# A change to a kernel

A Trainium2 kernel in raw Bass. Each change is traced through the code before it is run; then its result is given, and at the end why.

## The inputs

From the reference program:

~~~python
kernel_name = 'mk_seq_postln_d1_jaxref_r4_5884d6'
~~~

The reference program's inputs, by name, type and shape:

~~~text
L0_attn_x: float32 [4, 2048, 256]
L0_attn_W_in: float32 [256, 1024]
L0_attn_conv_w: float32 [512, 4]
L0_attn_conv_b: float32 [512]
L0_attn_W_x: float32 [512, 48]
L0_attn_W_dt: float32 [16, 512]
L0_attn_b_dt: float32 [512]
L0_attn_A_log: float32 [512, 16]
L0_attn_D: float32 [512]
L0_attn_W_out: float32 [512, 256]
L0_ffn_w_gate: int32 [768, 256]
L0_ffn_w_up: int32 [768, 256]
L0_ffn_w_down: int32 [256, 768]
~~~

## The kernel

This version passes the check below. Parts that the changes do not touch are left out, as marked.

~~~python
from contextlib import ExitStack
import numpy as np
import concourse.bass as bass
from concourse import mybir
F32 = mybir.dt.float32
F32R = mybir.dt.float32r
F16 = mybir.dt.float16
I32 = mybir.dt.int32
ALU = mybir.AluOpType
ACT = mybir.ActivationFunctionType
P = 128
T = 512
TT = T // P
KCONV = 4
HALO = KCONV - 1
LN_EPS = 1e-5
W_SCALE = 1.0 / 127.0
EXP_SET = "natural_log_exp_and_others"
SILU_SET = "silu_and_others"
FILL_AT = {"xin0": (-1, -1), "xin1": (-1, 0), "xin2": (1, 1), "xin3": (4, 4), "yt0": (4,), "yt1": (6,), "yt2": (7,),
           "yt3": (7,), "conv0": (8,), "o0": (12, 12, 12, 13), "conv1": (14,), "o1": (17, 17, 17, 17),
           "o2": (17, 17, 17, 17), "o3": (18, 18, 18, 19), "conv2": (19,), "res0": (21, 21), "conv3": (22,),
           "res1": (24, 25), "res2": (25, 25), "res3": (26, 26), "x1t0": (31,), "x1t1": (31,), "gate0": (34, 34),
           "gate1": (34, 35), "gate2": (37, 37), "gate3": (38, 38), "gate4": (38, 38), "gate5": (38, 38),
           "dtb": (40, 41, 42, 43), "up0": (43, 43), "dt0": (45,), "ct": (46,), "up1": (46, 46), "dt1": (46,),
           "up2": (48, 49), "dt2": (49,), "up3": (50, 50), "up4": (52, 52), "up5": (52, 52), "dt3": (52,),
# ... lines 27 to 29 left out
FRONT = ("xin", "conv", "res", "dtb", "ct", "dt")
# ... lines 31 to 33 left out
F_AT = {name: n for n, name in enumerate(F_FILLS)}
K_AT = {name: n for n, name in enumerate(K_FILLS)}
FILL_BANKS, HT_BANKS = 2, 2
REST = 3
TURN_AT, ADD_AT, WEIGH_AT, BACK_AT = (4, 4, 5, 6), (5, 6, 7), (6,), (9,)
GT = 3
READ_AT = {"conv0": 12, "conv1": 18, "conv2": 22, "conv3": 26, "ct": 48, "down0": 57, "down1": 60, "down2": 60,
           "down3": 62, "dt0": 48, "dt1": 50, "dt2": 52, "dt3": 57, "dtb": 45, "gate0": 37, "gate1": 37, "gate2": 39,
           "gate3": 40, "gate4": 41, "gate5": 41, "o0": 15, "o1": 18, "o2": 18, "o3": 21, "res0": 25, "res1": 27,
           "res2": 29, "res3": 29, "up0": 45, "up1": 48, "up2": 50, "up3": 51, "up4": 52, "up5": 52, "x1t0": 32,
           "x1t1": 33, "xin0": 3, "xin1": 3, "xin2": 5, "xin3": 6, "yt0": 5, "yt1": 6, "yt2": 8, "yt3": 8}
# ... lines 45 to 52 stand in the diff
assert len(FIRST_FILLS) % FIRST_BANKS == 0
STORE_AT = max(BEAT["norm"][1] + 1 - 64, 0)
AHEAD = 2
SILUS = sorted(BEAT[name] for name in ("silu uz", "silu gate"))
SAVE_AT = 3
assert all(b - a > AHEAD + 1 for a, b in zip(SILUS, SILUS[1:]))
def due(names, beat):
    return [name for name in names if READ_AT[name] == beat]
# ... lines 61 to 65 left out
def in_steps(at, beat, first, last):
    return not (first if beat < at else last)
def tiles_due(kind, beat):
    return [n for n, at in enumerate(BEAT[kind]) if at == beat]
def mamba_swiglu(nc, x, x_t, w_in, conv_w, conv_b, w_x, w_dt, b_dt, a_log, d_skip, w_out, w_gate_t, w_up_t,
                 w_down_t, out):
    rows, DM = x.shape
    DI = w_out.shape[0]
    NS = a_log.shape[1]
    R = w_dt.shape[0]
    HID = w_down_t.shape[0]
    SEQ = 2048
    NCH = rows // T
    PER_SEQ = SEQ // T
    KK, DB, HB = DM // P, DI // P, HID // P
# ... lines 81 to 83 left out
    PIECE = 2
# ... lines 85 to 88 left out
    XB, XC = 32, 64
    XD = P
# ... lines 91 to 97 left out
    with ExitStack() as ctx:
# ... lines 99 to 102 left out
        def sem(name):
            return ctx.enter_context(nc.semaphore(name))
# ... lines 105 to 109 left out
        wg_s = sb("wg_s", [P, KK, HID], F32R)
        wu_s = sb("wu_s", [P, KK, HID], F32R)
        wd_s = sb("wd_s", [P, HB, DM])
        convw_s = sb("convw_s", [P, DB, GROUPS])
        convb_s = sb("convb_s", [P, DB])
# ... lines 115 to 118 left out
        ident = sb("ident", [P, P])
        eps_s = sb("eps_s", [P, 1])
        xt_s = sb("xt_s", [P, KK, T])
        xin = sb("xin", [P, DB, HALO + T + HALO])
# ... lines 123 to 126 left out
        du = sb("du", [P, 2, DB, T])
        xd = sb("xd", [XD, T])
        ct = sb("ct", [P, 2, TT, NS])
        brep = sb("brep", [P, 2, PIECE, T])
# ... lines 131 to 134 left out
        acc = sb("acc", [P, 2, REST, DI])
        gt = sb("gt", [P, GT, DI])
        kb = sb("kb", [P, HB, T])
        xr = sb("xr", [P, 2, TT, DM])
        x1t = sb("x1t", [P, 2, KK, T], F32R)
        row_sum, neg_mean, sq = sb("row_sum", [P, 2, TT]), sb("neg_mean", [P, TT]), sb("sq", [P, TT])
        rstd = sb("rstd", [P, TT])
        nmr = sb("nmr", [P, TT])
        da = [bank(f"da{n}") for n in range(2)]
# ... lines 144 to 147 left out
        win_loaded, res_loaded = sem("win_loaded"), sem("res_loaded")
        conv_loaded, w_loaded = sem("conv_loaded"), sem("w_loaded")
        small_loaded = sem("small_loaded")
        ones_set, wdt_zero = sem("ones_set"), sem("wdt_zero")
        ident_zero, ident_ready, tiles_set = sem("ident_zero"), sem("ident_ready"), sem("tiles_set")
        taps_ready, a_exp, a_ready, w_ready = sem("taps_ready"), sem("a_exp"), sem("a_ready"), sem("w_ready")
        da_ready, dbu_ready, h_ready = sem("da_ready"), sem("dbu_ready"), sem("h_ready")
        ht_ready, acc_begun, acc_done = sem("ht_ready"), sem("acc_begun"), sem("acc_done")
        first_turned, gt_ready, gt_back, first_done = (sem(name) for name in
                                                       ("first_turned", "gt_ready", "gt_back", "first_done"))
        carry_saved, zeros_set = sem("carry_saved"), sem("zeros_set")
        first_loaded = [sem(f"first_loaded{m}") for m in range(DB)]
# ... lines 160 to 165 stand in the diff
        b_loaded = [sem(f"b_loaded{n}") for n in range(2)]
        xr_loaded = [sem(f"xr_loaded{n}") for n in range(2)]
        kp_ready, skip_done = sem("kp_ready"), sem("skip_done")
        y_ready, res1_done = sem("y_ready"), sem("res1_done")
        high_cut, high_ready, low_ready = sem("high_cut"), sem("high_ready"), sem("low_ready")
        gate_raw, gate_ready, hid_ready = sem("gate_raw"), sem("gate_ready"), sem("hid_ready")
        res2_done, mean_ready, sq_done = sem("res2_done"), sem("mean_ready"), sem("sq_done")
        rstd_step, nmr_ready, x1_ready = sem("rstd_step"), sem("nmr_ready"), sem("x1_ready")
# ... lines 174 to 180 stand in the diff
        def xt_place(c):
            return kb[:, 0:KK, :] if isinstance(c, int) and c == 1 else xt_s[:, :, :]
        def tap_rows(c, m, rows):
            if isinstance(c, int) and c == 0 and m:
                return (h[rows, 0, :, 0:T], h[rows, 1, :, 0:T], dbu[rows, :, :])[m - 1]
            return xs[rows, :, :]
        def after(eng, semaphore, value):
            if not isinstance(value, int) or value > 0:
                eng.wait_ge(semaphore, value)
        def fill_bank(name):
            return fill_banks[FILLS.index(name) % FILL_BANKS]
        def front_bank(c, name):
            if isinstance(c, int) and c == 0:
                return (fill_banks + ht + [ht_first, y_first])[FIRST_AT[name] % FIRST_BANKS]
            return fill_bank(name)
        def front_filled(c, name):
            if isinstance(c, int) and c == 0:
                return FIRST_AT[name] + 1
            return c * NF + (F_AT[name] + 1)
        def ahead(beat):
            for start in SILUS:
                if start < beat <= start + AHEAD:
# ... lines 203 to 210 stand in the diff
            unit.tensor_tensor(d, d, du[:, par, m, :], ALU.add).then_inc(delta_ready, 1)
            eng.wait_ge(delta_ready, c * DB + m + 1)
            unit.tensor_tensor(du[:, par, m, :], d, u[:, par, m, :], ALU.mult).then_inc(du_ready, 1)
        def steps(step):
            for i in range(NCH):
                step(i, i % 2)
        @block.sync
        def _(sp):
            def load_xt(c):
                sp.dma_start(xt_place(c), xt_v[:, :, bass.ds(c * T, T)]).then_inc(xt_loaded, 16)
            def tokens(flat, start):
                return flat[bass.ds(start, T * DM)].rearrange("(t p d) -> p t d", p=P, t=TT)
            def load_x(c, par):
                sp.dma_start(xr[:, par, :, :], tokens(x_flat, c * (T * DM))).then_inc(xr_loaded[par], 16)
            def store(c, par):
                sp.wait_ge(o_ready, TT * (c + 1))
                sp.dma_start(tokens(out_flat, c * (T * DM)), xr[:, par, :, :]).then_inc(out_stored, 16)
            def shift_xin(c, m):
                if m == 0 or isinstance(c, int) and c == 0:
# ... lines 230 to 236 stand in the diff
                for half in range(2):
                    after(sp, b_loaded[half], 8 * NB * c)
                after(sp, xd_ready, 2 * c + 2)
                sp.dma_start(b_rows, xd[XB:XB + NS, :]).then_inc(b_written, 16)
            def spread_b(c, p, later=0):
                if p == 0:
                    after(sp, b_written, c * 16 + 16 * (later + 1))
                    if later:
                        after(sp, dbu_ready, (c * 8 + (NB - 1)) * (NH // 8))
                else:
                    after(sp, dbu_ready, c * NH + (later * NH + (p - 1) * PIECE * DB))
                sp.dma_start(brep[:, p % 2, :, :],
                             b_rows[p * PIECE:(p + 1) * PIECE, :].partition_broadcast(P))\
                    .then_inc(b_loaded[p % 2], 16)
            load_xt(0)
            w_in_v = w_in.rearrange("(k p) n -> p k n", p=P)
            sp.dma_start(win_s[:, :, 0:DI], w_in_v[:, :, 0:DI]).then_inc(win_loaded, 16)
            sp.dma_start(convw_s[:, :, :], conv_w.rearrange("p (m g) -> p m g", m=DB)).then_inc(conv_loaded, 16)
            sp.dma_start(convb_s[:, :], conv_b).then_inc(conv_loaded, 16)
            sp.dma_start(win_s[:, :, DI:2 * DI], w_in_v[:, :, DI:2 * DI]).then_inc(res_loaded, 16)
            w_x_v = w_x.rearrange("(m p) n -> p m n", p=P)
            sp.dma_start(wx_s[:, :, 0:R], w_x_v[:, :, 0:R]).then_inc(small_loaded, 16)
            sp.dma_start(wx_s[:, :, XB:XB + NS], w_x_v[:, :, R:R + NS]).then_inc(small_loaded, 16)
            sp.dma_start(wx_s[:, :, XC:XC + NS], w_x_v[:, :, R + NS:R + 2 * NS]).then_inc(small_loaded, 16)
            sp.wait_ge(wdt_zero, 1)
            sp.dma_start(wdt_s[0:R, :], w_dt).then_inc(small_loaded, 16)
            sp.dma_start(wdt_s[R:R + 1, :], b_dt.rearrange("(a n) -> a n", a=1)).then_inc(small_loaded, 16)
            sp.dma_start(a_s[:, :, :], a_log.rearrange("(m p) n -> p m n", p=P)).then_inc(small_loaded, 16)
# ... lines 265 to 279 stand in the diff
                + [(max(READ_AT[f"xin{m}"] - 1, FILL_AT[f"conv{m - 1}"][-1] + 1 if m else 0), ("xin", m))
                   for m in range(DB)]
                + [(STORE_AT, ("store", 0)), (STORE_AT + 6, ("load x", 0))]
                + [(max(FILL_AT["xin3"][-1], FILL_AT["res3"][-1]) + 1, ("xt", 0)),
                   (max(READ_AT["dtb"], PIECE * DB * (NB - 2) + 1), ("write b", 0))])]
            def step(i, par):
                first, last = [isinstance(i, int) and i == c for c in (0, NCH - 1)]
                for kind, n in SP_ORDER:
                    if kind == "b":
                        spread_b(i, n)
                    elif kind == "next b" and not last:
                        spread_b(i, n, 1)
                    elif kind == "xin" and not last:
                        shift_xin(i + 1, n)
                    elif kind == "write b" and not last:
                        write_b(i + 1)
                    elif kind == "store" and not (isinstance(i, int) and i < 2):
                        store(i - 2, par)
                    elif kind == "load x" and not (isinstance(i, int) and i < 2):
                        sp.wait_ge(out_stored, 16 * (i - 1))
                        load_x(i, par)
                    elif kind == "xt" and not (isinstance(i, int) and i + 2 >= NCH):
                        after(sp, fp_ready, (i + 1) * NF + max(F_AT[name] for name in ("xin3", "res3")) + 1)
# ... lines 303 to 305 left out
            for t in range(TT):
                sp.wait_ge(o_ready, TT * (NCH - 1) + t + 1)
                sp.dma_start(out[(NCH - 1) * T + t * P:(NCH - 1) * T + (t + 1) * P, :], xr[:, (NCH - 1) % 2, t, :])\
                    .then_inc(out_stored, 16)
            sp.wait_ge(xt_loaded, 16 * NCH)
            sp.wait_ge(out_stored, 16 * (NCH - 1) + 16 * TT)
            sp.wait_ge(b_written, 16 * NCH)
        @block.tensor
        def _(pe):
# ... lines 315 to 330 left out
            def wait_bank(i, name):
# ... lines 332 to 337 left out
                while True:
                    n -= FILL_BANKS
                    if n < 0:
                        n = max(k for k in range(len(FILLS)) if (k - n) % FILL_BANKS == 0)
                        back_by += 1
                        if isinstance(i, int) and i - back_by < -1:
# ... lines 344 to 346 left out
                    if isinstance(i, int) and not 0 <= i + later < NCH or not front and seen:
# ... lines 348 to 353 left out
            def in_proj(c, name, m, k):
# ... lines 355 to 357 left out
                mm = nc.tensor.matmul(front_bank(c, name)[:, :], win_s[:, k, m * P:(m + 1) * P], xt_place(c)[:, k, :],
                                      start=(k == 0), stop=(k == KK - 1))
                if k == KK - 1:
                    mm.then_inc(fp_ready, 1)
            def conv(c, name, m):
                if isinstance(c, int) and c == 0:
                    pe.wait_ge(first_loaded[m], 16 * KCONV)
                else:
                    if m + 1 < DB:
                        pe.wait_ge(xin_ready, c * (DB + 1) + (m + 3))
                    pe.wait_ge(xs_loaded, 16 * KCONV * DB * (c - 1) + 16 * KCONV * (m + 1))
                wait_bank(c - 1, name)
                for g in range(GROUPS):
                    mm = nc.tensor.matmul(front_bank(c, name)[g * GROUP:(g + 1) * GROUP, :], taps[:, m, g, :],
# ... lines 372 to 379 stand in the diff
                if m == DB - 1:
                    mm.then_inc(fp_ready, 1)
            def turn_c(c):
                pe.wait_ge(xd_ready, 2 * c + 2)
                wait_bank(c - 1, "ct")
                for t in range(TT):
                    mm = nc.tensor.transpose(front_bank(c, "ct")[:, t * NS:(t + 1) * NS],
                                             xd[XC:XC + NS, t * P:(t + 1) * P], ident[XC:XC + NS, XC:XC + NS])
                mm.then_inc(fp_ready, 1)
            def dt_proj(c, name, m):
                pe.wait_ge(xd_ready, 2 * c + 2)
                wait_bank(c - 1, name)
                nc.tensor.matmul(front_bank(c, name)[:, :], wdt_s[:, m * P:(m + 1) * P], xd[:, :],
                                 start=True, stop=True).then_inc(fp_ready, 1)
            def turn_sum(c, name, par, m):
                pe.wait_ge(acc_done, (c + 1) * NSUM)
                wait_bank(c + 1, name)
                for t in range(REST):
                    mm = nc.tensor.transpose(fill_bank(name)[:, t * P:(t + 1) * P],
                                             acc[:, par, t, m * P:(m + 1) * P], ident[:, :])
                mm.then_inc(kp_ready, 1)
            def out_proj(c, name, t, m):
# ... lines 402 to 404 left out
                mm = nc.tensor.matmul(fill_bank(name)[:, 0:DM], kb[:, m, t * P:(t + 1) * P], wout_s[:, m, :],
# ... lines 406 to 408 left out
            def turn_x1(c, name, par, k):
                pe.wait_ge(x1_ready, (c + 1) * TT)
# ... lines 411 to 415 left out
            def hidden(c, name, w, n, k):
                if k == 0:
                    pe.wait_ge(high_ready, (c + 1) * KK)
                    pe.wait_ge(low_ready, (c + 1) * KK)
# ... lines 420 to 470 left out
            def turn(bank, n, t):
                for m in range(DB):
                    mm = nc.tensor.transpose(bank[:, m * P:(m + 1) * P], h[:, n % 2, m, t * P:(t + 1) * P], ident[:, :])
                return mm
            def turn_first(i, n):
                pe.wait_ge(h_ready, i * NH + (n + 1) * DB)
                after(pe, gt_ready, i * NS + n)
                turn(ht_first, n, 0).then_inc(first_turned, 1)
            def turn_rest(i, n, t):
# ... lines 480 to 484 left out
                else:
                    after(pe, acc_done, i * NSUM + (before if before < 0 else before - REST) + 1)
                turn(ht[q % HT_BANKS], n, t).then_inc(ht_ready, 1)
            def turn_back(i, n):
                if n == 0:
                    after(pe, first_done, i * DB)
                pe.wait_ge(gt_ready, i * NS + n + 1)
                for m in range(DB):
                    mm = nc.tensor.matmul(y_first[:, m * P:(m + 1) * P], lhsT=gt[:, (i * NS + n) % GT, m * P:(m + 1) * P],
                                          rhs=ident[:, :], is_transpose=True, start=(n == 0 and m == 0),
                                          stop=(n == NS - 1 and m == DB - 1), skip_group_check=True)
                mm.then_inc(gt_back, 1)
            def turns(i, beat, first, last):
                for t, at in enumerate(TURN_AT):
                    due_now = state_due(at, i, beat)
                    if due_now is not None and in_steps(at, beat, first, last):
                        if t:
                            turn_rest(*due_now, t)
                        else:
                            turn_first(*due_now)
# ... lines 505 to 538 stand in the diff
                    if not (isinstance(i, int) and i + 2 >= NCH):
                        fill_ahead(i, beat)
            steps(step)
            for beat in range(NH):
                turns(NCH, beat, False, True)
                fill(NCH, (NCH - 1) % 2, beat, False, True)
        @block.scalar
        def _(act):
            def copy(dst, src):
                return nc.scalar.activation(dst, src, ACT.Copy)
            def front(c, par, beat):
                if beat == 0:
                    start = T + (HALO if c % PER_SEQ == 0 else 0)
                    after(act, xin_ready, c * (DB + 1))
                    copy(xin[:, :, 0:HALO], xin[:, :, start:start + HALO]).then_inc(xin_ready, 1)
                read_front(c, par, due(F_FILLS, beat))
            def read_front(c, par, names):
                for name in names:
                    m = int(name[-1]) if name[-1].isdigit() else 0
                    b = front_bank(c, name)
                    act.wait_ge(fp_ready, front_filled(c, name))
                    if name[:3] == "xin":
# ... lines 561 to 566 stand in the diff
                        after(act, skip_done, (c - 2) * DB + m + 1)
                        nc.scalar.activation(u[:, par, m, :], b[:, :], ACT.Identity,
                                             bias=convb_s[:, m:m + 1]).then_inc(conv_raw, 1)
                    elif name == "dtb":
                        after(act, b_written, 16 * c)
                        nc.scalar.activation(xd[:, :], b[0:XD, :], ACT.Identity, bias=ones_row[:, 0:1])\
                            .then_inc(xd_ready, 2)
                    elif name == "ct":
                        copy(ct[:, par, :, :], b[:, 0:TT * NS].rearrange("p (t n) -> p t n", n=NS))\
                            .then_inc(ct_ready, 1)
# ... lines 577 to 600 stand in the diff
                    act.wait_ge(nmr_ready, 2 * c + 1)
                elif isinstance(c, int):
                    after(act, nmr_ready, 2 * c)
                nc.scalar.activation(neg_mean[:, :], row_sum[:, which, :], ACT.Copy, scale=-1.0 / DM)\
                    .then_inc(mean_ready, 1)
            def reciprocal_std(c, par, which):
                if which:
                    act.wait_ge(x1_ready, TT * (c + 1))
                elif isinstance(c, int):
                    after(act, o_ready, TT * c)
                act.wait_ge(mean_ready, 2 * c + which + 1)
                for t in range(TT):
                    nc.scalar.activation(squares[:, t, :], xr[:, par, t, :], ACT.Square, bias=neg_mean[:, t:t + 1],
                                         accum_out=sq[:, t:t + 1]).then_inc(sq_done, 1)
                act.wait_ge(sq_done, TT * (2 * c + which + 1))
                nc.scalar.activation(rstd[:, :], sq[:, :], ACT.Ln, bias=eps_s[:, 0:1], scale=1.0 / DM)\
# ... lines 617 to 619 left out
            def normalise(c, par, which, done):
                act.wait_ge(nmr_ready, 2 * c + which + 1)
                for t in range(TT):
                    nc.scalar.activation(xr[:, par, t, :], xr[:, par, t, :], ACT.Identity, bias=nmr[:, t:t + 1],
                                         scale=rstd[:, t:t + 1]).then_inc(done, 1)
            def back(c, par, beat):
                alone = isinstance(c, int) and c == NCH - 1
                for name in due(K_FILLS, beat):
                    n = int(name[-1])
                    b = fill_bank(name)
                    if name[:3] == "x1t":
                        act.wait_ge(kp_ready, c * NK + K_AT[name] + 1)
                        copy(high16(n), b[:, :]).then_inc(high_cut, 1)
                        act.wait_ge(high_cut, c * KK + n + 1)
# ... lines 634 to 642 left out
            def tile_norm(c, par, which, t):
                k = which * TT + t
                if which:
                    act.wait_ge(x1_ready, TT * (c + 1))
                else:
                    act.wait_ge(o_ready, TT * c)
# ... lines 649 to 651 left out
                act.wait_ge(sq_done, TT * 2 * c + k + 1)
# ... lines 653 to 666 left out
            def exp(i, par, beat):
                n, m = beat // DB, beat % DB
                if n == 0:
                    act.wait_ge(delta_ready, i * DB + m + 1)
                slot = ahead(beat)
                if slot is None:
                    dst, used = da[beat % 2], beat - 2
                    while ahead(used) is not None:
                        used -= 2
                else:
                    dst = da_ahead[:, slot, :]
                    window = SILUS.index(beat - slot - 1)
                    used = (SILUS[window - 1] - (0 if window else NH)) + 1 + slot
                after(act, h_ready, i * NH + used + 1)
                nc.scalar.activation(dst[:, :], delta[:, par, m, :], ACT.Exp, scale=a_s[:, m, n:n + 1])\
                    .then_inc(da_ready, 1)
            def weigh(i, par, n):
# ... lines 684 to 686 left out
                after(act, gt_back, i * NS + n + 1 - GT)
                nc.scalar.activation(gt[:, (i * NS + n) % GT, :], ht_first[:, :], ACT.Copy, scale=ct[:, par, 0, n:n + 1])\
                    .then_inc(gt_ready, 1)
            def begin_sum(i, par, k):
                act.wait_ge(ct_ready, i + 1)
                act.wait_ge(ht_ready, i * NREST + k + 1)
                nc.scalar.activation(acc[:, par, k, :], ht[k % HT_BANKS][:, :], ACT.Copy, scale=ct[:, par, 1 + k, 0:1])\
                    .then_inc(acc_begun, 1)
            def sums(i, par, beat, first, last):
                due_now = state_due(WEIGH_AT[0], i, beat)
                if due_now is not None and in_steps(WEIGH_AT[0], beat, first, last):
                    c, n = due_now
                    weigh(c, par if beat >= WEIGH_AT[0] else 1 - par, n)
                for k in range(REST):
                    if beat == ADD_AT[k] and not last:
                        begin_sum(i, par, k)
            nc.scalar.preload_act_table_set(SILU_SET)
# ... lines 704 to 725 stand in the diff
                    if not first:
                        back(i - 1, 1 - par, beat)
                    if not last:
                        front(i + 1, 1 - par, beat)
# ... lines 730 to 739 stand in the diff
                    nc.scalar.preload_act_table_set(SILU_SET)
                sums(NCH, NCH % 2, beat, False, True)
                norms(NCH - 2, NCH % 2, NH + beat)
                back(NCH - 1, (NCH - 1) % 2, beat)
                if beat == READ_AT["gate5"]:
                    nc.scalar.preload_act_table_set(EXP_SET)
        @block.gpsimd
        def _(pool):
            nc.gpsimd.memset(ident[:, :], 0.0).then_inc(ident_zero, 1)
            pool.wait_ge(ident_zero, 1)
            nc.gpsimd.affine_select(out=ident[:, :], in_=ident[:, :], compare_op=ALU.not_equal, fill=1.0, base=0,
                                    pattern=[[-1, P]], channel_multiplier=1).then_inc(ident_ready, 1)
            def gate_y(c, par, m):
                if m == 0:
                    pool.wait_ge(z_ready, c + 1)
                pool.wait_ge(first_done, c * DB + m + 1)
                pool.wait_ge(skip_done, c * DB + m + 1)
                nc.gpsimd.tensor_tensor(kb[:, m, :], kb[:, m, :], z[:, par, m, :], ALU.mult).then_inc(y_ready, 1)
            def times_b(i, par, beat):
# ... lines 759 to 761 left out
                if n % PIECE == 0 and m == 0:
                    piece = n // PIECE
                    pool.wait_ge(b_loaded[piece % 2], 8 * NB * i + 16 * (piece // 2 + 1))
                after(pool, h_ready, i * NH + beat + 1 - DBU)
                nc.gpsimd.tensor_tensor(dbu[:, beat % DBU, :], du[:, par, m, :],
                                        brep[:, n // PIECE % 2, n % PIECE, :], ALU.mult).then_inc(dbu_ready, 1)
            def shift(c, which):
                pool.wait_ge(mean_ready, 2 * c + which + 1)
                pool.wait_ge(rstd_step, 2 * (2 * c + which + 1))
                nc.gpsimd.tensor_tensor(nmr[:, :], neg_mean[:, :], rstd[:, :], ALU.mult).then_inc(nmr_ready, 1)
# ... lines 772 to 775 left out
            def step(i, par):
                first, last = [isinstance(i, int) and i == c for c in (0, NCH - 1)]
# ... lines 778 to 800 left out
        def _(dve):
# ... lines 802 to 808 left out
            def skip(par, m, times, y, done):
                nc.vector.scalar_tensor_tensor(out=kb[:, m, times], in0=u[:, par, m, times], scalar=d_s[:, m:m + 1],
                                               in1=y, op0=ALU.mult, op1=ALU.add).then_inc(done, 1)
# ... lines 812 to 814 left out
            def back(c, par, beat):
# ... lines 816 to 818 left out
                for name in due(K_FILLS, beat):
                    n, m = K_AT[name], int(name[-1])
                    if name[:2] == "yt":
# ... lines 822 to 825 left out
                        if alone:
                            dve.wait_ge(z_ready, c + 1)
# ... lines 828 to 850 left out
                for k in tiles_due("x1 low", beat):
                    dve.wait_ge(high_cut, c * KK + k + 1)
                    nc.vector.tensor_tensor(x1t[:, 1, k, :], fill_bank(f"x1t{k}")[:, :], high16(k), ALU.subtract)\
                        .then_inc(low_ready, 1)
            def tile_shift(c, which, t):
                k = which * TT + t
                dve.wait_ge((res1_done, res2_done)[which], (c + which) * TT + t + 1)
                dve.wait_ge(nmr_ready, 2 * c + (TT if which else 0))
# ... lines 859 to 864 left out
            def scan(i, beat):
# ... lines 866 to 872 left out
                nc.vector.tensor_tensor_scan(h[:, n % 2, m, 0:T], da[beat % 2][:, :] if slot is None
                                             else da_ahead[:, slot, :], dbu[:, beat % DBU, :],
                                             carry[:, n, m:m + 1], ALU.mult, ALU.add).then_inc(h_ready, 1)
            def sum_states(i, par, n, k):
# ... lines 877 to 884 left out
                nc.vector.scalar_tensor_tensor(out=acc[:, par, k, :], in0=ht[q % HT_BANKS][:, :],
                                               scalar=ct[:, par, 1 + k, n:n + 1], in1=acc[:, par, k, :],
                                               op0=ALU.mult, op1=ALU.add).then_inc(acc_done, 1)
            def sums(i, par, beat, first, last):
                for k, at in enumerate(ADD_AT):
                    due_now = state_due(at, i, beat)
                    if due_now is not None and in_steps(at, beat, first, last):
# ... lines 892 to 894 left out
            nc.vector.memset(carry[:, :, :], 0.0).then_inc(tiles_set, 1)
            nc.vector.memset(xin[:, :, T:T + 2 * HALO], 0.0).then_inc(tiles_set, 1)
            nc.vector.memset(wx_s[:, :, R:XB], 0.0).then_inc(tiles_set, 1)
            nc.vector.memset(wx_s[:, :, XB + NS:XC], 0.0)
            nc.vector.memset(wx_s[:, :, XC + NS:XD], 0.0).then_inc(tiles_set, 1)
            nc.vector.memset(ones_row[:, :], 0.0).then_inc(ones_set, 1)
            dve.wait_ge(ones_set, 1)
            nc.vector.memset(ones_row[0:XB, :], 1.0).then_inc(ones_set, 1)
# ... lines 903 to 905 left out
            nc.vector.memset(eps_s[:, :], LN_EPS).then_inc(tiles_set, 1)
            nc.vector.memset(row_sum[:, :, :], 0.0).then_inc(res2_done, TT)
            dve.wait_ge(res2_done, TT)
            dve.wait_ge(tiles_set, 5)
            dve.wait_ge(ident_ready, 1)
            dve.wait_ge(conv_loaded, 32)
            nc.vector.tensor_reduce(eye[:, :], ident[:, :].rearrange("p (j k) -> p j k", k=KCONV), mybir.AxisListType.X,
                                    ALU.add).then_inc(eye_ready, 1)
            dve.wait_ge(eye_ready, 1)
            for m in range(DB):
# ... lines 916 to 934 stand in the diff
            steps(step)
            for beat in range(NH):
                sums(NCH, NCH % 2, beat, False, True)
                back(NCH - 1, (NCH - 1) % 2, beat)
def groups_apart(w):
    xin, res = w[:, :w.shape[1] // 2], w[:, w.shape[1] // 2:]
    xin = xin.reshape(w.shape[0], -1, KCONV, P // KCONV).swapaxes(2, 3).reshape(xin.shape)
    return np.concatenate([xin, res], axis=1)
def taps_first(w):
    group = P // KCONV
    return w.reshape(-1, group, KCONV).transpose(1, 2, 0).reshape(P, -1)
# ... lines 946 to 970 left out
~~~

## The check

Each version is built for the chip and then run in the instruction-level simulator with its race detector on. The run must end, and the outputs must be finite and agree with the reference within bounds. A version can fail by a data race, a semaphore race, a deadlock, NaN or inf, wrong values, a read of memory that it has not written, or a refusal by the build. The simulator fills memory that was never written with NaN and refuses most reads of bytes that still belong to an earlier tile.

## Change 1, to the kernel above

~~~diff
--- before.py
+++ after.py
@@ -45,8 +45,9 @@
 BEAT = {"gate y": [8, 10, 12, 14], "times u": [54, 55, 59, 61], "x1 low": [33, 33], "mean": [23, 64],
         "rstd": [24, 64], "shift": [26, 65], "norm": [27, 68], "silu uz": 31, "silu gate": 43,
         "first skip": [6, 6, 8, 8]}
-FIRST_FILLS = ["xin0", "xin1", "xin2", "xin3", "conv0", "res0", "conv1", "res1", "conv2", "res2", "conv3", "res3",
-               "dtb", "dt0", "dt1", "dt2", "dt3", "ct"]
+FIRST_FILLS = ["xin0", "xin1", "xin2", "xin3", "conv0", "conv1", "conv2", "conv3", "dtb", "dt0", "dt1", "dt2", "dt3",
+               "ct", "res0", "res1", "res2", "res3"]
+WARM = 20
 FIRST_AT = {name: n for n, name in enumerate(FIRST_FILLS)}
 FIRST_BANKS = FILL_BANKS + HT_BANKS + 2
 assert sorted(FIRST_FILLS) == sorted(F_FILLS)
@@ -160,6 +161,7 @@
         eye_ready, xs_loaded = sem("eye_ready"), sem("xs_loaded")
         xt_loaded, fp_ready, xin_ready = sem("xt_loaded"), sem("fp_ready"), sem("xin_ready")
         res_raw, conv_raw, u_ready, z_ready = sem("res_raw"), sem("conv_raw"), sem("u_ready"), sem("z_ready")
+        first_b_ready, rows_set = sem("first_b_ready"), sem("rows_set")
         xd_ready, ct_ready, softplus_step = sem("xd_ready"), sem("ct_ready"), sem("softplus_step")
         relu_ready = sem("relu_ready")
         delta_ready, du_ready, b_written = sem("delta_ready"), sem("du_ready"), sem("b_written")
@@ -174,7 +176,10 @@
         o_ready, out_stored = sem("o_ready"), sem("out_stored")
         block = ctx.enter_context(nc.Block())
         def integers(n):
-            return acc[:, n, :, :].rearrange("p t d -> p (t d)")[:, 0:KK * HID].rearrange("p (k n) -> p k n", k=KK)
+            flat = (kb[:, KK:KK + 3, :].rearrange("p n t -> p (n t)"), z[:, 1, :, :].rearrange("p m t -> p (m t)"))[n]
+            return flat[:, 0:KK * HID].rearrange("p (k n) -> p k n", k=KK)
+        def row_of_b(n):
+            return acc[:, 0, n, 0:P]
         def high16(k):
             return kb[:, HB - KK + k, :].bitcast(F16)[:, 0:T]
         squares = kb[:, HB - 1, :].bitcast(mybir.dt.bfloat16).rearrange("p (t d) -> p t d", t=TT)
@@ -203,8 +208,10 @@
                     return beat - start - 1
             return None
         def times_u(eng, unit, c, par, m):
-            if m == 0:
-                eng.wait_ge(u_ready, c + 1)
+            if isinstance(c, int) and c == 0:
+                eng.wait_ge(conv_raw, m + 1)
+            elif m == 0:
+                eng.wait_ge(u_ready, c)
             d = delta[:, par, m, :]
             eng.wait_ge(relu_ready, c * DB + m + 1)
             eng.wait_ge(softplus_step, (c * DB + m + 1) * 3)
@@ -230,7 +237,7 @@
                     sp.wait_ge(xin_ready, c * (DB + 1) + (m + 2))
                 else:
                     sp.wait_ge(fp_ready, c * NF + (F_AT[f"conv{m - 1}"] + 1))
-                for k in range(KCONV):
+                for k in range(0, KCONV, 2 if isinstance(c, int) and c == 0 else 1):
                     sp.dma_start(tap_rows(c, m, slice(k, P, KCONV)), xin[:, m, k:k + T])\
                         .then_inc(first_loaded[m] if isinstance(c, int) and c == 0 else xs_loaded, 16)
             def write_b(c):
@@ -265,15 +272,15 @@
             sp.dma_start(d_s[:, :], d_skip).then_inc(small_loaded, 16)
             for m in range(DB):
                 shift_xin(0, m)
+            write_b(0)
+            sp.wait_ge(b_written, 16)
+            spread_b(0, 1)
             sp.dma_start(wout_s[:, :, :], w_out.rearrange("(m p) n -> p m n", p=P)).then_inc(w_loaded, 16)
             for tile, w in ((integers(0), w_gate_t), (integers(1), w_up_t), (wd_s[:, :, :], w_down_t)):
                 sp.dma_start(tile.bitcast(I32), w.rearrange("(k p) n -> p k n", p=P)).then_inc(w_loaded, 16)
             load_xt(1)
             load_x(0, 0)
             load_x(1, 1)
-            write_b(0)
-            spread_b(0, 0)
-            spread_b(0, 1)
             SP_ORDER = [kind for _, kind in sorted(
                 [(PIECE * DB * (p - 1), ("b", p)) for p in range(2, NB)]
                 + [(NH - PIECE * DB + PIECE * DB * p, ("next b", p)) for p in range(2)]
@@ -372,8 +379,11 @@
                                           tap_rows(c, m, slice(0, P))[:, g, :], start=True, stop=True)
                 mm.then_inc(fp_ready, 1)
             def dt_b(c, par, m):
+                if isinstance(c, int) and c == 0:
+                    pe.wait_ge(conv_raw, m + 1)
+                elif m == 0:
+                    pe.wait_ge(u_ready, c)
                 if m == 0:
-                    pe.wait_ge(u_ready, c + 1)
                     wait_bank(c - 1, "dtb")
                 mm = nc.tensor.matmul(front_bank(c, "dtb")[0:XD, :], wx_s[:, m, :], u[:, par, m, :],
                                       start=(m == 0), stop=(m == DB - 1))
@@ -505,34 +515,47 @@
                 due_now = state_due(BACK_AT[0], i, beat)
                 if due_now is not None and in_steps(BACK_AT[0], beat, first, last):
                     turn_back(*due_now)
+            def first_b(n):
+                nc.tensor.matmul(da[n][:, :], row_of_b(n), xd[:, :],
+                                 start=True, stop=True).then_inc(first_b_ready, 1)
+            pe.wait_ge(ident_ready, 1)
+            for n in range(WARM):
+                nc.tensor.transpose(da[1][:, n % TT * P:(n % TT + 1) * P], ident[:, :], ident[:, :])
             pe.wait_ge(win_loaded, 16)
-            pe.wait_ge(ident_ready, 1)
             for m in range(DB):
                 for k in range(KK):
                     in_proj(0, f"xin{m}", m, k)
             pe.wait_ge(taps_ready, DB * GROUPS)
+            pe.wait_ge(rows_set, PIECE)
+            pe.wait_ge(small_loaded, 16 * 7)
+            pe.wait_ge(tiles_set, 5)
+            conv(0, "conv0", 0)
+            for m in range(1, DB):
+                conv(0, f"conv{m}", m)
+                dt_b(0, 0, m - 1)
+            dt_b(0, 0, DB - 1)
+            dt_proj(0, "dt0", 0)
+            for n in range(PIECE):
+                first_b(n)
+            for m in range(1, DB):
+                dt_proj(0, f"dt{m}", m)
+            turn_c(0)
             pe.wait_ge(res_loaded, 16)
             for m in range(DB):
-                conv(0, f"conv{m}", m)
+                after(pe, relu_ready, m)
                 for k in range(KK):
                     in_proj(0, f"res{m}", DB + m, k)
-            pe.wait_ge(small_loaded, 16 * 7)
-            pe.wait_ge(tiles_set, 5)
-            for m in range(DB):
-                dt_b(0, 0, m)
-            for m in range(DB):
-                dt_proj(0, f"dt{m}", m)
-            turn_c(0)
             for n, name in enumerate(FIRST_FILLS[-FIRST_BANKS:]):
                 if n == FILL_BANKS:
                     for beat in range(NH):
                         fill_ahead(-1, beat)
                 s, _, count = taken[name]
                 pe.wait_ge(s, count)
-            pe.wait_ge(w_loaded, 16 * 4)
-            pe.wait_ge(w_ready, 3)
             def step(i, par):
                 first, last = [isinstance(i, int) and i == c for c in (0, NCH - 1)]
+                if isinstance(i, int) and i == 1:
+                    pe.wait_ge(w_loaded, 16 * 4)
+                    pe.wait_ge(w_ready, 3)
                 for beat in range(NH):
                     turns(i, beat, first, False)
                     fill(i, 1 - par, beat, not last, not first)
@@ -561,6 +584,8 @@
                         act.wait_ge(xin_ready, c * (DB + 1) + 1)
                         copy(xin[:, m, HALO:HALO + T], b[:, :]).then_inc(xin_ready, 1)
                     elif name[:3] == "res":
+                        if isinstance(c, int) and c == 1 and m == 0:
+                            act.wait_ge(w_ready, 2)
                         after(act, y_ready, (c - 2) * DB + m + 1)
                         copy(z[:, par, m, :], b[:, :]).then_inc(res_raw, 1)
                     elif name[:4] == "conv":
@@ -577,24 +602,23 @@
                     else:
                         d = delta[:, par, m, :]
                         done = (c * DB + m) * 3
-                        nc.scalar.activation(du[:, par, m, :], b[:, :], ACT.Relu).then_inc(relu_ready, 1)
+                        if not (isinstance(c, int) and c == 0):
+                            nc.scalar.activation(du[:, par, m, :], b[:, :], ACT.Relu).then_inc(relu_ready, 1)
                         nc.scalar.activation(d, b[:, :], ACT.Abs).then_inc(softplus_step, 1)
                         act.wait_ge(softplus_step, done + 1)
                         nc.scalar.activation(d, d, ACT.Exp, scale=-1.0).then_inc(softplus_step, 1)
                         act.wait_ge(softplus_step, done + 2)
                         nc.scalar.activation(d, d, ACT.Ln, bias=1.0).then_inc(softplus_step, 1)
             def silu_uz(c, par):
-                nc.scalar.preload_act_table_set(SILU_SET)
                 act.wait_ge(conv_raw, (c + 1) * DB)
                 nc.scalar.activation(u[:, par, :, :], u[:, par, :, :], ACT.Silu).then_inc(u_ready, 1)
+                silu_z(c, par)
+            def silu_z(c, par):
                 act.wait_ge(res_raw, (c + 1) * DB)
                 nc.scalar.activation(z[:, par, :, :], z[:, par, :, :], ACT.Silu).then_inc(z_ready, 1)
-                nc.scalar.preload_act_table_set(EXP_SET)
             def silu_g(c):
-                nc.scalar.preload_act_table_set(SILU_SET)
                 act.wait_ge(gate_raw, (c + 1) * HB)
                 nc.scalar.activation(kb[:, :, :], kb[:, :, :], ACT.Silu).then_inc(gate_ready, 1)
-                nc.scalar.preload_act_table_set(EXP_SET)
             def minus_mean(c, which):
                 act.wait_ge((res1_done, res2_done)[which], (c + which + 1) * TT)
                 if which:
@@ -704,22 +728,32 @@
             act.wait_ge(conv_loaded, 32)
             act.wait_ge(tiles_set, 5)
             copy(xin[:, :, 0:HALO], xin[:, :, T:T + HALO]).then_inc(xin_ready, 1)
-            read_front(0, 0, FIRST_FILLS[:FIRST_AT["conv3"] + 1])
-            act.wait_ge(conv_raw, DB)
-            nc.scalar.activation(u[:, 0, :, :], u[:, 0, :, :], ACT.Silu).then_inc(u_ready, 1)
-            read_front(0, 0, ["res3"])
-            act.wait_ge(res_raw, DB)
-            nc.scalar.activation(z[:, 0, :, :], z[:, 0, :, :], ACT.Silu).then_inc(z_ready, 1)
+            for m in range(DB):
+                read_front(0, 0, [f"xin{m}"])
+                act.wait_ge(xin_ready, m + 2)
+                for k in range(1, KCONV, 2):
+                    act.dma_start(tap_rows(0, m, slice(k, P, KCONV)), xin[:, m, k:k + T]).then_inc(first_loaded[m], 16)
+            for m in range(DB):
+                act.wait_ge(fp_ready, front_filled(0, f"conv{m}"))
+                nc.scalar.activation(u[:, 0, m, :], front_bank(0, f"conv{m}")[:, :], ACT.Silu,
+                                     bias=convb_s[:, m:m + 1]).then_inc(conv_raw, 1)
             nc.scalar.preload_act_table_set(EXP_SET)
             act.wait_ge(small_loaded, 16 * 7)
             nc.scalar.activation(a_s[:, :, :], a_s[:, :, :], ACT.Exp).then_inc(a_exp, 1)
-            read_front(0, 0, FIRST_FILLS[FIRST_AT["res3"] + 1:])
+            read_front(0, 0, ["dtb", "dt0", "dt1"])
             act.wait_ge(a_ready, 1)
+            act.wait_ge(b_loaded[0], 16)
+            exp(0, 0, 0)
+            read_front(0, 0, ["dt2"])
+            exp(0, 0, 1)
+            read_front(0, 0, ["dt3"])
             def step(i, par):
                 first, last = [isinstance(i, int) and i == c for c in (0, NCH - 1)]
                 for beat in range(NH):
-                    if ahead(beat) is None:
+                    if ahead(beat) is None and not (first and beat < 2):
                         exp(i, par, beat)
+                    if first and beat == 3:
+                        read_front(0, 0, ["ct", "res0", "res1", "res2", "res3"])
                     sums(i, par, beat, first, False)
                     if not (isinstance(i, int) and i < 2):
                         norms(i - 2, par, NH + beat)
@@ -730,10 +764,16 @@
                     if beat in SILUS:
                         for b in range(beat + 1, beat + 1 + AHEAD):
                             exp(i, par, b)
+                        nc.scalar.preload_act_table_set(SILU_SET)
                     if beat == BEAT["silu uz"] and not last:
                         silu_uz(i + 1, 1 - par)
-                    if beat == BEAT["silu gate"] and not first:
-                        silu_g(i - 1)
+                    if beat == BEAT["silu gate"]:
+                        if first:
+                            silu_z(0, 0)
+                        else:
+                            silu_g(i - 1)
+                    if beat in SILUS:
+                        nc.scalar.preload_act_table_set(EXP_SET)
             steps(step)
             for beat in range(NH):
                 if beat == READ_AT["gate0"]:
@@ -916,19 +956,38 @@
                 for g in range(GROUPS):
                     nc.vector.tensor_scalar(taps[:, m, g, :], eye[:, :], convw_s[:, m, g:g + 1], None, ALU.mult)\
                         .then_inc(taps_ready, 1)
-            dve.wait_ge(w_loaded, 16 * 4)
-            for n, w in enumerate((wg_s, wu_s)):
-                nc.vector.tensor_copy(w[:, :, :], integers(n).bitcast(I32)).then_inc(w_ready, 1)
-            nc.vector.tensor_scalar(wd_s[:, :, :], wd_s[:, :, :].bitcast(I32), W_SCALE, None, ALU.mult)\
-                .then_inc(w_ready, 1)
+            for n in range(PIECE):
+                nc.vector.tensor_copy(row_of_b(n), ident[:, XB + n:XB + n + 1].broadcast_to([P, P])).then_inc(rows_set, 1)
+            def first_relu(m):
+                name = f"dt{m}"
+                dve.wait_ge(softplus_step, 3 * m + 1)
+                nc.vector.tensor_scalar(du[:, 0, m, :], front_bank(0, name)[:, :], 0.0, None, ALU.max)\
+                    .then_inc(relu_ready, 1)
+            def cast(n):
+                if n == 0:
+                    dve.wait_ge(w_loaded, 16 * 4)
+                if n < 2:
+                    nc.vector.tensor_copy((wg_s, wu_s)[n][:, :, :], integers(n).bitcast(I32)).then_inc(w_ready, 1)
+                else:
+                    nc.vector.tensor_scalar(wd_s[:, :, :], wd_s[:, :, :].bitcast(I32), W_SCALE, None, ALU.mult)\
+                        .then_inc(w_ready, 1)
             dve.wait_ge(a_exp, 1)
             nc.vector.tensor_scalar(a_s[:, :, :], a_s[:, :, :], -1.0, None, ALU.mult).then_inc(a_ready, 1)
-            for m in range(DB):
-                times_u(dve, nc.vector, 0, 0, m)
+            for n in range(PIECE):
+                dve.wait_ge(first_b_ready, n + 1)
+                nc.vector.tensor_copy(brep[:, 0, n, :], da[n][:, :]).then_inc(b_loaded[0], 8)
+                first_relu(n)
+            times_u(dve, nc.vector, 0, 0, 0)
             def step(i, par):
                 first = isinstance(i, int) and i == 0
                 for beat in range(NH):
+                    if first and beat + 1 < DB:
+                        if beat:
+                            first_relu(beat + 1)
+                        times_u(dve, nc.vector, 0, 0, beat + 1)
                     scan(i, beat)
+                    if first and beat % 4 == 0 and 2 <= beat // 4 < 5:
+                        cast(beat // 4 - 2)
                     sums(i, par, beat, first, False)
                     if not first:
                         back(i - 1, 1 - par, beat)
~~~

### Trace

1. The diff, hunk by hunk.
   - `FIRST_FILLS`: new order, with the res fills last; `WARM = 20`.
   - New semaphores `first_b_ready`, `rows_set`.
   - `integers(n)`: from `acc` to `kb[:, KK:KK+3]` and `z[:, 1]`; `row_of_b(n)` is `acc[:, 0, n, 0:P]`.
   - `times_u`, `dt_b`: chunk 0 waits on `conv_raw`, later chunks on `u_ready` at c.
   - `shift_xin`: SP issues k = 0, 2 for chunk 0. SP prologue: `write_b(0)` and `spread_b(0, 1)` early, `spread_b(0, 0)` gone.
   - PE prologue: warm transposes into `da[1]`, new order, `first_b` into `da[0]`, `da[1]`; weight waits move to step 1.
   - ACT: wait `w_ready` 2, no Relu in chunk 0, Silu straight from PSUM, `silu_z`, tap DMAs, early exps.
   - DVE: `rows_set`, `first_relu`, `cast`, B copies, `times_u` inside the step.

2. Fill numbers. PE finishes in the order xin0–3 (1–4), conv0–3 (5–8), dtb 9, dt0–3 (10–13), ct 14, res0–3 (15–18). `dt_b` increments only at m = 3, after conv3, so dtb is 9. `first_b` increments another semaphore. `front_filled` agrees at every entry.

3. Banks, six in rotation: xin0–3 in 0–3, conv0 4, conv1 5, conv2 0, conv3 1, dtb 2, dt0 3, dt1 4, dt2 5, dt3 0, ct 1, res0 2, res1 3, res2 4, res3 5. The definitions of `taken` and `wait_bank` are left out. A dt bank now has two readers: ACT's Abs, then DVE's `first_relu` after `softplus_step` 3m+1. If `taken` for dt counts only `softplus_step`, can PE overwrite the bank under DVE? For res1–3, `after(pe, relu_ready, m)` demands 1, 2, 3, exactly dt0, dt1, dt2. That closes three of the four.

4. dt3 is in bank 0 and no `relu_ready` 4 is printed on PE. The next write there is `fill_ahead`, called when n == 2, after the `taken` waits of dt3 and ct. `ct_ready` is raised by ACT's copy inside `read_front(0, 0, ["ct", ...])` at beat 3, issued after `exp(0, 0, 3)`. That exp waits `delta_ready` 4, raised by `times_u(3)`, which waits `relu_ready` 4. The ct bank has no reader but that copy, so its release follows the relu of dt3 through this chain. Closed.

5. B rows. `row_of_b(n)` is column 32+n of the identity, spread over 128 columns, so the matmul gives `xd[XB+n]` on every partition, the same rows as `b_rows[0:2]`. `xd` is filled in all 128 rows by dtb, and `dt_proj` waited `xd_ready` 2. PE waited `rows_set` 2 before conv. The operands are SBUF and the output stays within one PSUM bank, as TensorE requires. Next writer of `acc` there: `begin_sum`, behind `ht_ready`, a later PE event.

6. Semaphore `b_loaded[0]`: two DVE copies add 8 each, 16 in all; Pool asks 16 for piece 0. Could the DMA of piece 2 fill the count early? `spread_b(0, 2)` waits `dbu_ready` 8, which comes after Pool's own wait. The chunk total stays 8·NB.

7. `da` reuse: the warm transposes and `first_b(1)` both write `da[1]` on PE in program order, and the Trainium skill's TensorE page says matmuls complete in order. DVE reads after `first_b_ready`. ACT's exps 0 and 1 come after `act.wait_ge(b_loaded[0], 16)`, so both DVE reads are finished. No bank collision remains.

8. Start-up cycle hunt. ACT: dtb, dt0, dt1, then `a_ready`, `b_loaded[0]`. DVE: `a_exp` (already issued by ACT), copy 0, relu 0 (softplus 1), copy 1, relu 1 (softplus 4), `times_u(0)` (softplus 3). ACT: exp 0, dt2, exp 1 waiting `delta_ready` 2. DVE at beat 0 runs `times_u(1)` before `scan`, so that arrives. Beat 1: relu 2 needs softplus 7, from dt2 before exp 1. Beat 2: relu 3 needs 10, from dt3 before step 0. PE's res1–3 need relu 1–3, all available; ACT takes res at beat 3. No cycle.

9. Taps: SP issues k 0, 2 and ACT k 1, 3; each adds 16, and `conv` asks 64 on `first_loaded[m]`, the full count. ACT waits `xin_ready` m+2 before its DMA. Does the halo copy of step 0 overwrite `xin` under a tap DMA? ACT first waited the conv fills, which waited those DMAs. Taps parked in `h` and `dbu` are read by conv before dtb, hence before any scan or Pool product.

10. Weights. HB is 6 and KK 2, so KK·HID = 1536 = 3·512, fitting `kb` slots 2–4; `z[:, 1]` has 2048. `xt_place(1)` uses slots 0–1. Four DMAs give `w_loaded` 64. `cast` runs at beats 8, 12, 16. Chunk 1's first write into `z[:, 1]` waits `w_ready` 2, while DVE casts without needing it. `kb` is rewritten by chunk 0's back work in step 1, which waits for PE results issued after PE's wait for `w_ready` 3. PE waits the weights in step 1, before out_proj or gate use.

11. `u_ready` now counts chunks from 1: before a wait for c, chunks 1..c have supplied c. Any use in left-out lines cannot be checked. Chunk 0's skip reads `u` on DVE after `times_u` waited `conv_raw` 1–4.

12. `z_ready`: chunk 1's `silu_z` at beat 31 raises it to 1; chunk 0's at beat 43 raises it to 2. Does `gate_y(0)`, waiting 1, read raw `z[:, 0]`? It runs only after `skip_done` and `first_done` of chunk 0, DVE events of step 1. DVE's back follows scans of step 1, whose `da_ready` comes from ACT exps issued after beat 43. The Trainium skill's PSUM page calls ScalarE's queue strict FIFO, which orders the silu before those exps. The increments come from one engine, so their order is fixed. The last chunk's total is NCH.

13. Table sets: Silu runs under the initial SILU_SET; exps ahead are issued before each switch, and EXP_SET returns after. Chunk 0's Silu has the same bias and argument as Identity followed by Silu.

14. Weighing: no certain fault. The riskiest accesses are PE's refill of dt3's bank, closed by ct's read behind `exp(0, 0, 3)`, and `z[:, 0]`, ordered by ACT's queue through step 1's scans. Left-out waits on `u_ready` or `taken` are the remaining doubt. The forecast is a pass.

Verdict before the run: it passes the check (chance of passing: 77 in 100).

### Result

The version passed the check.

## Why change 1 passed

A near version failed with a data race:

~~~text
PsumBankConflict: PSUM bank conflict (core 0): Activation READ(ht1) and the earlier DVE READ(ht1) both use PSUM bank 3, partitions 0-31, and nothing orders them: the earlier instruction is DVE instruction #32 and engine Activation is only synchronized with DVE instructions through #30.
Prior Instruction I-20793 : DVE TensorScalarPtr wait:S[fp_ready]>=10 out=[dt.float32@du_set:[[4096, 128], [1, 512]]] in=[dt.float32@ht1_set:[[512, 128], [1, 512]], 0] op0=AluOpType.max reverse0=False op1=AluOpType.bypass reverse1=False apply_transpose=False is_tensor_scalar_addr=False is_scalar_tensor_tensor=False is_tensor_tensor_scan=False negate_second_output=False  update:S[relu_ready]++1
[cut]
~~~

From that version to this one:

~~~diff
--- before.py
+++ after.py
@@ -543,6 +543,5 @@
             pe.wait_ge(res_loaded, 16)
             for m in range(DB):
-                if m == 0:
-                    pe.wait_ge(relu_ready, DB)
+                after(pe, relu_ready, m)
                 for k in range(KK):
                     in_proj(0, f"res{m}", DB + m, k)
@@ -962,5 +961,5 @@
             def first_relu(m):
                 name = f"dt{m}"
-                dve.wait_ge(fp_ready, front_filled(0, name))
+                dve.wait_ge(softplus_step, 3 * m + 1)
                 nc.vector.tensor_scalar(du[:, 0, m, :], front_bank(0, name)[:, :], 0.0, None, ALU.max)\
                     .then_inc(relu_ready, 1)
@@ -975,16 +974,15 @@
             dve.wait_ge(a_exp, 1)
             nc.vector.tensor_scalar(a_s[:, :, :], a_s[:, :, :], -1.0, None, ALU.mult).then_inc(a_ready, 1)
-            first_relu(0)
             for n in range(PIECE):
                 dve.wait_ge(first_b_ready, n + 1)
                 nc.vector.tensor_copy(brep[:, 0, n, :], da[n][:, :]).then_inc(b_loaded[0], 8)
-            first_relu(1)
+                first_relu(n)
             times_u(dve, nc.vector, 0, 0, 0)
-            for m in range(2, DB):
-                first_relu(m)
             def step(i, par):
                 first = isinstance(i, int) and i == 0
                 for beat in range(NH):
                     if first and beat + 1 < DB:
+                        if beat:
+                            first_relu(beat + 1)
                         times_u(dve, nc.vector, 0, 0, beat + 1)
                     scan(i, beat)
~~~

The easiest place to break is the new second reader of the dt banks. In the kernel before the change, ACT ran both Relu and Abs on a dt bank, so one engine read it. Now `first_relu` on DVE reads `front_bank(0, name)` while ACT reads the same bank for Abs.

The rule is on the Trainium skill's PSUM page: two engines on one bank and quadrant at once collide, reads against reads included. The message says the same of bank 3, partitions 0-31.

`dve.wait_ge(softplus_step, 3 * m + 1)` keeps it right. Abs makes the first of the three increments per m, so DVE starts only after ACT's read has completed.

The near version waited `fp_ready` instead. That orders DVE after PE's fill but not against ACT. The message's DVE instruction #32 waits `fp_ready` >= 10, applies max and writes `du_set`. That is `first_relu(0)`, since dt0 is fill 10 and index 9 % 6 = 3 selects `ht[1]`. The Activation read is not named; it is likely Abs of dt0. ACT was synchronized with DVE only through #30.

The trace in hindsight. The forecast was right, but the deciding pair was never asked about. Step 3 states that DVE's `first_relu` comes "after `softplus_step` 3m+1", then tests only PE's overwrite of the bank. Step 8 uses the same counts (1, 4, 7, 10) only against deadlock. Step 14 ranks the refill of dt3's bank and `z[:, 0]` as riskiest; the near run shows the two reads of a dt bank were the nearer risk.



Steps 3, 4 and 14 lean on the left-out `taken`, step 11 on left-out uses of `u_ready`, and step 12 on partly omitted DVE back code. The pass settles these for the simulator; a chip run is not run.

To carry over. When part of a PSUM tile's evacuation moves to a second engine, check that the two engines' reads of that bank are ordered with each other, as well as after the fill and before the refill.
